# A change to a kernel

A Trainium2 kernel in raw Bass. Each change is traced through the code before it is run; then its result is given, and at the end why.

## The inputs

From the reference program:

~~~python
kernel_name = 'mk_early_fusion_d2_tok_img1024_r4_8a9f63'
~~~

The reference program's inputs, by name, type and shape:

~~~text
x: float32 [32, 3, 96, 96]
txt: float32 [32, 32, 256]
L0_tok_W: float32 [256, 768]
L0_tok_b: float32 [256]
L0_attn_Wq: float32 [256, 256]
L0_attn_bq: float32 [256]
L0_attn_Wk: float32 [256, 256]
L0_attn_bk: float32 [256]
L0_attn_Wv: float32 [256, 256]
L0_attn_bv: float32 [256]
L0_attn_Wo: float32 [256, 256]
L0_attn_bo: float32 [256]
L0_ffn_router_w: float32 [64, 256]
L0_ffn_e_bias: float32 [64]
L0_ffn_Wg: float32 [64, 256, 128]
L0_ffn_Wu: float32 [64, 256, 128]
L0_ffn_Wd: float32 [64, 128, 256]
L0_ffn_SWg: float32 [256, 256]
L0_ffn_SWu: float32 [256, 256]
L0_ffn_SWd: float32 [256, 256]
L1_attn_W_A: float32 [16, 256]
L1_attn_W_V: float32 [256, 256]
L1_attn_W_O: float32 [256, 256]
L1_attn_b_O: float32 [256]
L1_ffn_W1: float32 [8, 256, 1024]
L1_ffn_b1: float32 [8, 1024]
L1_ffn_W2: float32 [8, 1024, 256]
L1_ffn_b2: float32 [8, 256]
L1_ffn_Wr: float32 [256, 8]
L1_ffn_br: float32 [8]
~~~

## The kernel

This version passes the check below. Parts that the changes do not touch are left out, as marked.

~~~python
import concourse.bass as bass
from concourse import mybir
from contextlib import ExitStack
import numpy as np
P = 128
D = 256
DC = D // P
B = 32
NPATCH = 36
NTXT = 32
S = NPATCH + NTXT
T = B * S
NT = T // P
PIN = 768
PC = PIN // P
H = 16
HD = D // H
HC = H // DC
# ... lines 19 to 21 left out
E0, K0, I0 = 64, 8, 128
G0, KG = 8, 4
SCALE0 = 2.5
REPLACED = -3e38
E1, F1 = 8, 1024
# ... lines 27 to 45 left out
NDFT = 2 * S - 1
NF = S
# ... lines 48 to 67 left out
    turn = 2 * np.pi * (f * j % NDFT) / NDFT
# ... lines 69 to 105 left out
def early_fusion(nc, a, out, upto=99):
    ctx = ExitStack()
    with ctx:
        k = {}
        def sb(name, shape, dt=fp32, stack=ctx):
            return stack.enter_context(nc.sbuf_tensor(name, shape, dt))
# ... lines 112 to 114 left out
        _, at = constants()
        cst = sb("cst", [P, a["consts"].shape[1]])
        logit1 = sb("logit1", [P, NT, E1])
        late = dict(w_a=sb("late_w_a", [P, DC, H]), w_v=sb("late_w_v", [P, DC, D]), w_o=sb("late_w_o", [P, DC, D]),
                    b_o=sb("late_b_o", [P, D]), wr=sb("late_wr", [P, DC, E1]), br=sb("late_br", [P, E1]))
        late_weights = (sb("late_w1", [P, 2, DC, F1]), sb("late_w2", [P, 2, FC1, D]),
                        sb("late_b1", [P, 2, FC1]), sb("late_b2", [P, 2, D]))
        _, w2, b1, b2 = late_weights
# ... lines 123 to 126 left out
        k.update(out=out, stage_sems=[], h=h, xn=xn, xT=xT, cst=cst, sb=sb, logit1=logit1, late=late, attn=attn,
                 late_weights=late_weights, x_rows_1=x_rows_1, h_rows_1=h_rows_1)
# ... lines 129 to 144 left out
def ring_sems(nc, k, name, n):
    return sems(nc, k, name, " ".join(str(i) for i in range(n)))
# ... lines 147 to 150 left out
def embed_and_norm(nc, a, k):
# ... lines 152 to 155 left out
    BATCHES = list(zip([0] + ENDS[:-1], ENDS))
    with ExitStack() as st:
        sb = lambda n, s, d=fp32: k["sb"](n, s, d, st)
# ... lines 159 to 179 left out
        ident = k["const"]("ident")
# ... lines 181 to 213 left out
                def root(i):
                    lo, hi = BATCHES[i]
                    act.wait_ge(measured, hi)
                    nc.scalar.activation(std[:, lo:hi], mv[:, lo:hi, 1], ACT.Sqrt, bias=eps[:, 0:1]).then_inc(rooted, 1)
                def move_turned(i):
                    for t in range(*BATCHES[i]):
                        act.wait_ge(turned_back, t + 1)
                        nc.scalar.activation(xT[:, :, t * P:(t + 1) * P],
                                             pn[:, t % 3, 0:D].rearrange("p (c n) -> p c n", c=DC),
                                             ACT.Copy).then_inc(turn_moved, 1)
# ... lines 224 to 253 left out
                def turn(i):
                    pe.wait_ge(moved, (i + 1) * DC)
                    for t in range(*BATCHES[i]):
                        if t >= 3:
                            pe.wait_ge(placed, t - 2)
                        for c in range(DC):
                            mm = nc.tensor.transpose(pt[:, t % 3, c * P:(c + 1) * P],
                                                     hflat[:, c, t * P:(t + 1) * P], ident)
                        mm.then_inc(turned, 1)
# ... lines 263 to 301 left out
def window_attention(nc, a, k, m, aT, wo):
    h, xT = k["h"], k["xT"]
    ident = k["const"]("ident")
    NBLK = B // ABLK
    CB = ABLK * S
    TILE = 2 * HD
    BANK = HC // 2 * TILE + HD
    def head_cols(c, m):
        bank = 2 * c + m // (HC // 2)
        first = bank * BANK - bank % 2 * HD + m % (HC // 2) * TILE
        return slice(first, first + TILE)
    with ExitStack() as st:
        sb = lambda n, s, d=fp32: k["sb"](f"wa_{n}", s, d, st)
# ... lines 315 to 326 left out
        outs = sb("outs", [P, 2, S])
# ... lines 328 to 394 left out
                def project(w, m, cols):
                    for c in range(DC):
                        mm = nc.tensor.matmul(pjob[:, 0:CB], w[:, c, m * P:(m + 1) * P], cols(c),
                                              start=(c == 0), stop=(c == DC - 1))
                    mm.then_inc(jobs_done, 1)
# ... lines 400 to 417 left out
                def turn(unit, slot4, slot2, first):
                    pe.wait_ge(exped, unit + 1)
                    if not first:
                        pe.wait_ge(turn_moved, unit)
                    for hd in range(HC):
                        mm = nc.tensor.transpose(pturn[0:S, hd // 4, (hd % 4) * S:(hd % 4 + 1) * S],
                                                 probs[:, slot4, hd, :], ident[0:S, 0:S])
                    mm.then_inc(turned, 1)
# ... lines 426 to 476 left out
                def normalise(unit, slot, early=False):
                    dve.wait_ge(weighted, unit + 1)
                    nc.vector.reciprocal(invsum[:, slot, :], pout[:, S:2 * S]).then_inc(inverted, 1)
                    dve.wait_ge(inverted, unit + 1)
                    if not early:
                        dve.wait_ge(placed, unit - 1)
                    nc.vector.tensor_tensor(outs[:, slot, :], pout[:, 0:S], invsum[:, slot, :], ALU.mult)\
                        .then_inc(normalised, 1)
# ... lines 485 to 542 left out
                def move_turned(unit, slot):
                    act.wait_ge(turned, unit + 1)
                    nc.scalar.activation(four(probsT[:, slot, :, :]),
                                         pturn[0:S, :, 0:4 * S].rearrange("q g (m n) -> q g m n", n=S),
                                         ACT.Copy).then_inc(turn_moved, 1)
# ... lines 548 to 572 left out
def places(k, st, name, E, K, n_slots):
    sb = lambda n, s, d=fp32: k["sb"](f"{name}_{n}", s, d, st)
    return dict(
        E=E, K=K, n_slots=n_slots, token="token" if K == K0 else "token_1",
        chosen=sb("chosen", [P, NT, E]),
        chosen_b=sb("chosen_b", [P, NT, E], bf16),
        before_b=sb("before_b", [P, P], bf16),
# ... lines 580 to 638 left out
    full, half = r["full_below"][:, :], r["half_below"][:, :]
# ... lines 640 to 645 left out
    for lo, hi in HOT_PARTS:
# ... lines 647 to 653 left out
    for part, (lo, hi) in enumerate(HOT_PARTS):
# ... lines 655 to 659 left out
def count_places(nc, dve, link, r, pcount, ptotal, beyond, ranks_ready, totals_ready):
    E, K = r["E"], r["K"]
# ... lines 662 to 679 left out
    for t0, n, ap in banks(pcount, E):
        last = vt(r["rank"][:, t0:t0 + n, :], ap, wide(r["base"], n), ALU.add)
# ... lines 682 to 686 left out
    for t in range(NT):
        last = nc.vector.max(r["slot8"][:, t, :], r["rank"][:, t, :])
# ... lines 689 to 695 left out
def part_experts(nc, k, link, r, counted):
    E = r["E"]
# ... lines 698 to 705 left out
    full, half = r["full_below"][:, :], r["half_below"][:, :]
# ... lines 707 to 712 left out
        mm = nc.tensor.matmul(prow[:, q * P:(q + 1) * P], r["tile_expert"][:, q:q + 1], k["const"]("ident"),
                              start=True, stop=True)
# ... lines 715 to 721 left out
def attention_and_mixture_0(nc, a, k):
    with ExitStack() as st:
        sb = lambda n, s, d=fp32: k["sb"](f"m0_{n}", s, d, st)
# ... lines 725 to 731 left out
        with ExitStack() as js:
# ... lines 733 to 737 left out
            aT = jb("aT", [P, DC, T])
# ... lines 739 to 745 left out
def join_and_route(nc, k, m, r, aT, wo):
    h, xn, xT = k["h"], k["xn"], k["xT"]
    ident = k["const"]("ident")
# ... lines 749 to 751 left out
    BATCHES = [(0, 2), (2, 6), (6, 10), (10, 14), (14, NT)]
    batch_of = {t: n for n, (lo, hi) in enumerate(BATCHES) for t in range(lo, hi)}
    with ExitStack() as rs:
# ... lines 755 to 786 left out
        with nc.Block() as block:
# ... lines 788 to 796 left out
                nc.gpsimd.tensor_copy(r["before_b"][:, :], k["const"]("before")).then_inc(set_up, 1)
# ... lines 798 to 851 left out
            def _(pe):
                def project(t):
                    if t >= 2:
                        pe.wait_ge(added, t - 1)
                    for c in range(DC):
                        mm = nc.tensor.matmul(pproj[:, t % 2, 0:D], aT[:, c, t * P:(t + 1) * P], wo[:, c, :],
                                              start=(c == 0), stop=(c == DC - 1))
                    mm.then_inc(projected, 1)
                def turn(t):
                    pe.wait_ge(normed, t + 1)
                    if t >= 2:
                        pe.wait_ge(turn_moved, t - 1)
                    for c in range(DC):
                        mm = nc.tensor.transpose(pturn[:, t % 2, c * P:(c + 1) * P], xn[:, t, c * P:(c + 1) * P], ident)
                    mm.then_inc(turned, 1)
# ... lines 867 to 885 left out
                chosen_b, sums_b, ones_b = r["chosen_b"], r["sums_b"], r["ones_b"]
                def counts_within():
                    for t0, n, _ in banks(pcount, E0):
                        nc.tensor.matmul(pcount[:, t0 // 8, 0:n * E0], r["before_b"][:, :],
                                         chosen_b[:, t0:t0 + n, :].rearrange("p t e -> p (t e)"), start=True, stop=False)
                def counts_of_bank(bank):
                    for u in range(7):
                        t, n = bank * 8 + u, 7 - u
                        last = bank == 0 and u == 6
# ... lines 895 to 936 left out
            def _(dve):
# ... lines 938 to 943 left out
                def measure(t):
                    dve.wait_ge(stated, t + 1)
                    nc.vector.bn_aggr(mv[:, t, :], stats[:, t, :]).then_inc(measured, 1)
                def normalise(n):
                    lo, hi = BATCHES[n]
                    dve.wait_ge(rooted, n + 1)
                    nc.vector.reciprocal(rstd[:, lo:hi], std[:, lo:hi]).then_inc(inverted, 1)
                    dve.wait_ge(measured, hi)
                    dve.wait_ge(inverted, n + 1)
                    for t in range(lo, hi):
                        nc.vector.tensor_scalar(xn[:, t, :], h[:, t, :], mv[:, t, 0:1], rstd[:, t:t + 1],
                                                ALU.subtract, ALU.mult).then_inc(normed, 1)
# ... lines 956 to 999 left out
                for t in range(NT):
                    last = nc.vector.max(best8[:, t, :], biased[:, t, :])
                link(last)
                for t in range(NT):
                    last = nc.vector.match_replace(r["rank"][:, t, :], best8[:, t, :], biased[:, t, :], REPLACED)
                link(last)
                nc.vector.tensor_scalar(r["chosen_b"][:, :, :], r["rank"][:, :, :], REPLACED, None, ALU.is_equal)\
# ... lines 1007 to 1052 left out
        for kk in range(K0):
# ... lines 1054 to 1056 left out
def expert_tiles_0(nc, a, k, ids, tile_expert_row, x_rows, y_rows, r, coef, wt):
    ident = k["const"]("ident")
# ... lines 1059 to 1073 left out
    with ExitStack() as es:
        sb = lambda n, s, d=fp32: k["sb"](f"x0_{n}", s, d, es)
# ... lines 1076 to 1087 left out
        (indexed, gathers, turned, turn_moved, up_done, gated, hid_ready, down_done, down_moved, late_in, weighed) = sems(
            nc, k, "x0", "indexed gathers turned turn_moved up_done gated hid_ready down_done down_moved late_in weighed")
# ... lines 1090 to 1092 left out
        with nc.Block() as block:
# ... lines 1094 to 1100 left out
            def _(sp):
# ... lines 1102 to 1110 left out
                late = k["late"]
                for name in ("w_a", "w_v", "w_o", "wr"):
                    sp.dma_start(late[name][:, :, :], a[name]).then_inc(late_in, 16)
                sp.dma_start(late["b_o"][:, :], a["b_o"].broadcast_to([P, D])).then_inc(late_in, 16)
                sp.dma_start(late["br"][:, :], a["br"].broadcast_to([P, E1])).then_inc(late_in, 16)
# ... lines 1116 to 1144 left out
            def _(pe):
                def turn(n, s, bank):
                    pe.wait_ge(x_in[s], (n + 1) * 16)
                    for c in range(DC):
                        mm = nc.tensor.transpose(pturn[:, bank, c * P:(c + 1) * P], x[:, s, c * P:(c + 1) * P], ident)
                    mm.then_inc(turned, 1)
                def up(j, s, rnd, bank):
# ... lines 1152 to 1156 left out
                    for side, (lane, _) in enumerate(sides):
                        for m in range(2):
                            for c in range(DC):
                                at = c * P + side * wide
                                for rows in range(0, P, wide):
                                    first = (m * DC + c) * I0 + rows
# ... lines 1163 to 1193 left out
            def _(act):
                def move_turned(j, s, bank):
                    act.wait_ge(turned, j + 1)
                    nc.scalar.activation(xt[:, s, :], pturn[:, bank, 0:D], ACT.Copy).then_inc(turn_moved, 1)
# ... lines 1198 to 1220 left out
            def _(dve):
                def multiply(j, s, bank):
                    dve.wait_ge(gated, j + 1)
                    nc.vector.tensor_tensor(hid[:, s, :], gate[:, s, :], pup[:, bank, P:2 * P], ALU.mult)\
                        .then_inc(hid_ready, 1)
# ... lines 1226 to 1230 left out
                def choice_norm(part):
                    if part:
                        dve.wait_ge(weighed, part)
# ... lines 1234 to 1244 left out
                def choice_part(t, part):
                    dve.wait_ge(weighed, 4 + 3 * t + part)
# ... lines 1247 to 1275 left out
                for j in (SLOTS0 - 2, SLOTS0 - 1):
                    multiply(j, j % R, j % 3)
                    move_down(False, j - 2, (j - 2) % R, ROUNDS - 1)
                for j in (SLOTS0 - 2, SLOTS0 - 1):
                    move_down(False, j, j % R, ROUNDS - 1)
def roll_layer(nc, a, k, r, wt, y_rows, shared_up, shared_down):
    h, xn, xT, late, logit1 = k["h"], k["xn"], k["xT"], k["late"], k["logit1"]
    x_rows = k["x_rows_1"]
# ... lines 1284 to 1305 stand in the diff
        for kind, ts in (("in", tiles_in(i - 1)), ("out", tiles_out(i - 3))):
            turns += [(kind, t) for t in ts]
            if ts:
                batches.append((kind, ts[0]))
    turn_at = {key: n for n, key in enumerate(turns)}
    batch_at = {key: n for n, key in enumerate(batches)}
    with ExitStack() as st:
        sb = lambda n, s, d=fp32: k["sb"](f"rl_{n}", s, d, st)
        idx = sb("idx", [P, NT * K0], u32)
        y = sb("y", [P, YR, K0, D])
        eps = sb("eps", [P, 1])
        stats, mv = (sb(n, [P, 2, NT, w]) for n, w in (("stats", 6), ("mv", 2)))
        std, rstd, shift = (sb(n, [P, 2, NT]) for n in ("std", "rstd", "shift"))
        z = sb("z", [H, GI, S])
        zpeak, zsum = sb("zpeak", [H, GI]), sb("zsum", [H, GI])
# ... lines 1321 to 1327 stand in the diff
        po = st.enter_context(nc.psum_tensor("rl_po", [P, 512], fp32))
        pt = st.enter_context(nc.psum_tensor("rl_pt", [P, 512], fp32))
# ... lines 1330 to 1336 stand in the diff
            nc, k, "rl", "indexed set_up added in_measured out_measured logged rooted scaled normed turned turn_moved z_done "
            "z_moved z_shifted exped z_normed z_turned zt_moved zf_done zf_moved v_done v_moved forwarded terms "
            "inverted out_moved projected proj_added logits rows_out chain")
        sh_up, sh_gated, sh_hid, sh_down, sh_added = sems(nc, k, "rl", "sh_up sh_gated sh_hid sh_down sh_added")
        SHARED = list(range(SHARED_EARLY, NT))
# ... lines 1342 to 1355 stand in the diff
                    for t in tiles_out(g):
                        sp.wait_ge(normed, turn_at["out", t] + 1)
                        sp.dma_start(x_rows[t * P:(t + 1) * P, :], xn[:, t, :]).then_inc(rows_out, 16)
                        sp.dma_start(k["h_rows_1"][t * P:(t + 1) * P, 0:D], h[:, t, :]).then_inc(rows_out, 16)
                sp.wait_ge(rows_out, 2 * NT * 16)
                sp.wait_ge(weights_in, 64)
            @block.gpsimd
            def _(pool):
# ... lines 1364 to 1411 stand in the diff
                    n = turn_at[kind, t]
                    pe.wait_ge(normed, n + 1)
                    if n:
                        pe.wait_ge(turn_moved, n)
                    for c in range(DC):
                        mm = nc.tensor.transpose(pt[:, c * P:(c + 1) * P], xn[:, t, c * P:(c + 1) * P], ident)
                    mm.then_inc(turned, 1)
                def mix_logits(g):
                    pe.wait_ge(turn_moved, turn_at["in", tiles_in(g)[-1]] + 1)
                    if g:
                        pe.wait_ge(zf_moved, g)
                    for c in range(DC):
# ... lines 1424 to 1445 stand in the diff
                    for b in range(GI):
                        mm = nc.tensor.transpose(pz[0:S, b * H:(b + 1) * H], z[:, b, :], ident[0:H, 0:H])
                    mm.then_inc(z_turned, 1)
                def forward_mix(g):
                    pe.wait_ge(zt_moved, g + 1)
                    for part in range(2):
# ... lines 1452 to 1498 stand in the diff
                        mm = nc.tensor.matmul(plog[:, t * E1:(t + 1) * E1], x4[:, t % 3, c * P:(c + 1) * P],
                                              late["wr"][:, c, :], start=(c == 0), stop=(c == DC - 1))
                    mm.then_inc(logits, 1)
                def shared_first(n):
# ... lines 1503 to 1509 left out
                    mm.then_inc(sh_up, 1)
                def shared_second(n):
                    pe.wait_ge(sh_hid, n + 1)
                    if n >= 2:
                        pe.wait_ge(sh_added, n - 1)
# ... lines 1515 to 1517 left out
                    mm.then_inc(sh_down, 1)
                for n in range(LATE + 2):
                    if n < LATE:
# ... lines 1521 to 1523 left out
                pe.wait_ge(sh_added, LATE)
                for i in range(STEPS):
                    g1, g2, g3 = i - 1, i - 2, i - 3
# ... lines 1527 to 1589 stand in the diff
                    if g:
# ... lines 1591 to 1601 stand in the diff
                    nc.scalar.activation(std[:, which, a:z], mv[:, which, a:z, 1], ACT.Ln, bias=eps[:, 0:1])\
                        .then_inc(logged, 1)
                    act.wait_ge(logged, batch_at[kind, ts[0]] + 1)
                    nc.scalar.activation(rstd[:, which, a:z], std[:, which, a:z], ACT.Exp, scale=-0.5).then_inc(rooted, 1)
                def normalise(kind, ts):
                    which = int(kind == "out")
                    act.wait_ge(scaled, batch_at[kind, ts[0]] + 1)
                    for t in ts:
                        nc.scalar.activation(xn[:, t, :], h[:, t, :], ACT.Identity, bias=shift[:, which, t:t + 1],
                                             scale=rstd[:, which, t:t + 1]).then_inc(normed, 1)
                def move_turned(kind, t):
                    act.wait_ge(turned, turn_at[kind, t] + 1)
                    if kind == "in":
                        nc.scalar.activation(xT[:, :, t * P:(t + 1) * P], pt[:, 0:D].rearrange("p (c n) -> p c n", c=DC),
                                             ACT.Copy).then_inc(turn_moved, 1)
                    else:
                        if t >= 3:
                            act.wait_ge(logits, t - 2)
                        nc.scalar.activation(x4[:, t % 3, :], pt[:, 0:D], ACT.Copy).then_inc(turn_moved, 1)
# ... lines 1621 to 1623 left out
                def move_mix_turned(g):
                    act.wait_ge(z_turned, g + 1)
                    nc.scalar.activation(zt[:, :, :].rearrange("s b m -> s (b m)"), pz[0:S, 0:GI * H], ACT.Copy)\
                        .then_inc(zt_moved, 1)
# ... lines 1628 to 1634 stand in the diff
                    act.wait_ge(sh_up, n + 1)
                    if n:
                        act.wait_ge(sh_hid, n)
                    nc.scalar.activation(sh_gate, pf[:, n % 3, 0:D], ACT.Silu).then_inc(sh_gated, 1)
                act.wait_ge(set_up, 1)
                tables = mybir.InstLoadActFuncSet(name=nc.get_next_instruction_name(), engine=mybir.EngineType.Activation,
                                                  act_func_set_id=LN_EXP_SET, ins=[], outs=[])
                nc.scalar.add_instruction(tables)
                for i in range(STEPS):
# ... lines 1644 to 1657 stand in the diff
                    for t in ins:
# ... lines 1659 to 1677 stand in the diff
            def _(dve):
                done = [0]
                def link(ins):
# ... lines 1681 to 1694 stand in the diff
                    nc.vector.bn_aggr(mv[:, which, t, :], stats[:, which, t, :])\
                        .then_inc(out_measured if which else in_measured, 1)
                def scale(kind, ts):
                    which, a, z = int(kind == "out"), ts[0], ts[-1] + 1
                    dve.wait_ge(rooted, batch_at[kind, a] + 1)
                    dve.wait_ge(out_measured if which else in_measured, z)
                    nc.vector.scalar_tensor_tensor(shift[:, which, a:z], mv[:, which, a:z, 0], -1.0, rstd[:, which, a:z],
                                                   ALU.mult, ALU.mult).then_inc(scaled, 1)
                def mix_shift(g):
                    dve.wait_ge(z_moved, g + 1)
                    link(nc.vector.tensor_reduce(zpeak[:, :], z[:, :, :], AX.X, ALU.max))
                    nc.vector.tensor_tensor(z[:, :, :], z[:, :, :], zpeak[:, :].unsqueeze(2).broadcast_to([H, GI, S]),
                                            ALU.subtract).then_inc(z_shifted, 1)
                def mix_norm(g):
                    dve.wait_ge(exped, g + 1)
                    link(nc.vector.tensor_reduce(zsum[:, :], z[:, :, :], AX.X, ALU.add))
# ... lines 1711 to 1735 stand in the diff
                        dve.wait_ge(sh_down, n - 1)
                    nc.vector.tensor_tensor(sh_hidden[:, n % 2, :], sh_gate, pf[:, n % 3, D:2 * D], ALU.mult).then_inc(sh_hid, 1)
                def shared_add(n):
# ... lines 1739 to 1788 stand in the diff
def mixture_1(nc, a, k):
    h = k["h"]
    with ExitStack() as st:
        sb = lambda n, s, d=fp32: k["sb"](f"m1_{n}", s, d, st)
# ... lines 1793 to 1798 left out
        r["chosen_b"] = sb("chosen_b", [P, NT, E1], bf16)
# ... lines 1800 to 1818 left out
        guessed_in = ring_sems(nc, k, "m1_guessed_in", LANES1)
        gate_out, = sems(nc, k, "m1", "gate_out")
        with ExitStack() as rs:
# ... lines 1822 to 1834 left out
            with nc.Block() as block:
# ... lines 1836 to 1871 left out
                def _(dve):
# ... lines 1873 to 1886 left out
                    vt(r["chosen_b"][:, :, :], order[:, :, :], wide(peak), ALU.is_equal).then_inc(chosen_ready, 1)
# ... lines 1888 to 1907 left out
def expert_tiles_1(nc, a, k, r, ids, ids_out, tile_expert_row, x_rows, w1, w2, guessed_in, gate_out):
    ident = k["const"]("ident")
    R = 2
    HB = 4
    PAIRED = LANES1 - 2
    def column(i):
        part = ORDER1[i][0][1]
# ... lines 1915 to 1917 left out
        for lane, part in sides:
# ... lines 1919 to 1921 left out
    with ExitStack() as es:
        sb = lambda n, s, d=fp32: k["sb"](f"x1_{n}", s, d, es)
# ... lines 1924 to 1932 left out
        (turned, turn_moved, up_done, hid_ready, down_done, down_moved, finished) = sems(
            nc, k, "x1", "turned turn_moved up_done hid_ready down_done down_moved finished")
        w1_in = ring_sems(nc, k, "x1_w1_in", LANES1)
        w2_in = ring_sems(nc, k, "x1_w2_in", LANES1)
        x_in = ring_sems(nc, k, "x1_x_in", R)
        h_in = ring_sems(nc, k, "x1_h_in", R)
        y_out = ring_sems(nc, k, "x1_y_out", R)
        with nc.Block() as block:
# ... lines 1941 to 2011 left out
            def _(pe):
                def turn(j):
                    s = j % R
                    pe.wait_ge(x_in[s], (j // R + 1) * 16)
                    if j >= R:
                        pe.wait_ge(turn_moved, j - R + 1)
                    for c in range(DC):
                        mm = nc.tensor.transpose(pturn[:, s, c * P:(c + 1) * P], x[:, s, c * P:(c + 1) * P], ident)
                    mm.then_inc(turned, 1)
                def up(j):
# ... lines 2022 to 2026 left out
                    for half in range(FC1 // HB):
                        if j >= R:
                            pe.wait_ge(hid_ready, (j - R) * 2 + half + 1)
                        for f in range(HB):
                            for side, (l, _) in enumerate(sides):
                                for c in range(DC):
                                    for rows in range(0, P, wide):
                                        first, to, at = (half * HB + f) * P + rows, f * P + side * wide, c * P + side * wide
# ... lines 2035 to 2145 left out
~~~

## The check

Each version is built for the chip and then run in the instruction-level simulator with its race detector on. The run must end, and the outputs must be finite and agree with the reference within bounds. A version can fail by a data race, a semaphore race, a deadlock, NaN or inf, wrong values, a read of memory that it has not written, or a refusal by the build. The simulator fills memory that was never written with NaN and refuses most reads of bytes that still belong to an earlier tile.

## Change 1, to the kernel above

~~~diff
--- before.py
+++ after.py
@@ -1284,22 +1284,19 @@
     ident = k["const"]("ident")
     fwd = [k["const"]("fwd_re"), k["const"]("fwd_im")]
     inv = [k["const"]("inv_re"), k["const"]("inv_neg"), k["const"]("inv_im"), k["const"]("inv_im")]
-    GI = 4
+    GI = 2
     NG = B // GI
     GC = GI * S
-    CP = 2 * S
     YR = 4
+    YH = K0 // 2
     def tiles_in(g):
         if not 0 <= g < NG:
             return []
-        return list(range(0 if g == 0 else 2 * g + 1, 2 * g + 3))
+        return [0, 1] if g == 0 else [g + 1]
     def tiles_out(g):
         if not 0 <= g < NG:
             return []
-        return list(range(2 * g, NT if g == NG - 1 else 2 * g + 2))
-    def pairs_out(g):
-        ts = tiles_out(g)
-        return [(ts[n] // 2, ts[n:n + 2]) for n in range(0, len(ts), 2)]
+        return [g, g + 1] if g == NG - 1 else [g]
     STEPS = NG + 3
     turns, batches = [], []
     for i in range(STEPS):
@@ -1321,7 +1318,7 @@
         zt = sb("zt", [S, GI, H])
         zf = sb("zf", [NF, 2, 2, GI, H])
         v = sb("v", [S, 2, GI, D])
-        term = sb("term", [NF, 2, 4, 2 * D])
+        term = sb("term", [NF, 2, 4, GI * D])
         aT = xT
         x4 = sb("x4", [P, 3, D])
         pz = st.enter_context(nc.psum_tensor("rl_pz", [P, 512], fp32))
@@ -1330,7 +1327,7 @@
         pr = st.enter_context(nc.psum_tensor("rl_pr", [P, 2, D], fp32))
         pv = st.enter_context(nc.psum_tensor("rl_pv", [P, 2, D], fp32))
         pf = st.enter_context(nc.psum_tensor("rl_pf", [P, 3, 512], fp32))
-        plog = po[:, GC:GC + NT * E1]
+        plog = po[:, DC * GC:DC * GC + NT * E1]
         (indexed, set_up, added, in_measured, out_measured, logged, rooted, scaled, normed, turned, turn_moved, z_done, z_moved,
          z_shifted, exped, z_normed, z_turned, zt_moved, zf_done, zf_moved, v_done, v_moved, forwarded, terms,
          inverted, out_moved, projected, proj_added, logits, rows_out, chain) = sems(
@@ -1342,14 +1339,14 @@
         LATE = len(SHARED)
         sh_gate, sh_hidden = x4[:, 0, :], x4[:, 1:3, :]
         sh_pdown = [pr[:, 0, :], pv[:, 0, :]]
-        y_in = ring_sems(nc, k, "rl_y_in", YR)
+        y_in = ring_sems(nc, k, "rl_y_in", 2 * YR)
         weights_in, = sems(nc, k, "rl", "weights_in")
         w1, w2, _, _ = k["late_weights"]
         with nc.Block() as block:
             @block.sync
             def _(sp):
                 for g in range(NG):
-                    if g == NG - 4:
+                    if g == NG - 8:
                         for s, e in enumerate(GUESSED[0:2]):
                             sp.dma_start(w1[:, s, :, :], a["w1"][e]).then_inc(weights_in, 16)
                             sp.dma_start(w2[:, s, :, :], a["w2"][e]).then_inc(weights_in, 16)
@@ -1364,48 +1361,14 @@
                 nc.gpsimd.tensor_copy(idx[:, :], r["slot"][:, :, :].rearrange("p t k -> p (t k)")).then_inc(indexed, 1)
                 nc.gpsimd.memset(eps[:, :], EPS).then_inc(set_up, 1)
                 pool.wait_ge(indexed, 1)
-                def first_half(g, kk):
-                    if kk == 1 and g >= 2:
-                        pool.wait_ge(projected, pairs_out(g - 2)[-1][0] + 1)
-                    elif kk == 3:
-                        pool.wait_ge(turned, turn_at["in", tiles_in(g)[-1]] + 1)
-                    elif kk == 4:
-                        pool.wait_ge(z_done, g + 1)
-                    elif kk == 5:
-                        pool.wait_ge(v_done, 2 * g + 1)
-                    elif kk == 7 and g >= 2:
-                        pool.wait_ge(turned, turn_at["out", tiles_out(g - 2)[-1]] + 1)
-                def second_half(g, kk):
-                    if kk == 1:
-                        pool.wait_ge(v_done, 2 * g)
-                    elif kk == 3 and g >= 2:
-                        pool.wait_ge(inverted, 2 * g - 3)
-                    elif kk == 5 and g >= 2:
-                        pool.wait_ge(inverted, 2 * g - 2)
-                    elif kk == 6:
-                        pool.wait_ge(z_turned, g)
-                paced = []
-                for n in range(LATE + 2):
-                    if n < LATE:
-                        paced.append((sh_up, n + 1))
-                    if n >= 2:
-                        paced.append((sh_down, n - 1))
                 for t in range(NT):
                     if t >= YR:
                         pool.wait_ge(added, (t - YR + 1) * K0)
                     for kk in range(K0):
                         n = t * K0 + kk
-                        if 1 <= n <= len(paced):
-                            pool.wait_ge(*paced[n - 1])
-                        if t >= YR:
-                            g = max(0, (t - YR - 1) // 2)
-                            if t - YR == tiles_in(g)[-1]:
-                                first_half(g, kk)
-                            elif g:
-                                second_half(g, kk)
                         nc.gpsimd.indirect_dma_start(y[:, t % YR, kk, :], None, y_rows,
                                                      bass.IndirectOffsetOnAxis(ap=idx[:, n:n + 1], axis=0))\
-                            .then_inc(y_in[t % YR], 16)
+                            .then_inc(y_in[t % YR * 2 + kk // YH], 16)
             @block.tensor
             def _(pe):
                 def turn(kind, t):
@@ -1424,22 +1387,21 @@
                         mm = nc.tensor.matmul(pz[0:H, 0:GC], late["w_a"][:, c, :], xT[:, c, g * GC:(g + 1) * GC],
                                               start=(c == 0), stop=(c == DC - 1))
                     mm.then_inc(z_done, 1)
-                def values(g, p):
-                    j = g * 2 + p
-                    if j:
-                        pe.wait_ge(v_moved, j)
-                    for b in range(2):
-                        n = j * 2 + b
+                def values(g):
+                    if g:
+                        pe.wait_ge(v_moved, g)
+                    for b in range(GI):
+                        n = g * GI + b
                         for c in range(DC):
                             mm = nc.tensor.matmul(pv[0:S, b, :], xT[:, c, n * S:(n + 1) * S], late["w_v"][:, c, :],
                                                   start=(c == 0), stop=(c == DC - 1))
                     mm.then_inc(v_done, 1)
-                def forward(g, p, part):
-                    n = (g * 2 + p) * 2 + part
-                    pe.wait_ge(v_moved, g * 2 + p + 1)
+                def forward(g, part):
+                    n = g * 2 + part
+                    pe.wait_ge(v_moved, g + 1)
                     if n >= 3:
                         pe.wait_ge(terms, 2 * (n - 2))
-                    nc.tensor.matmul(pf[0:NF, n % 3, :], fwd[part], v[:, g % 2, 2 * p:2 * p + 2, :].rearrange("s b n -> s (b n)"),
+                    nc.tensor.matmul(pf[0:NF, n % 3, :], fwd[part], v[:, g % 2, :, :].rearrange("s b n -> s (b n)"),
                                      start=True, stop=True).then_inc(forwarded, 1)
                 def turn_mix(g):
                     pe.wait_ge(z_normed, g + 1)
@@ -1452,47 +1414,39 @@
                         mm = nc.tensor.matmul(pz[0:NF, (1 + part) * GI * H:(2 + part) * GI * H], fwd[part],
                                               zt[:, :, :].rearrange("s b m -> s (b m)"), start=True, stop=True)
                     mm.then_inc(zf_done, 1)
-                def invert(g, p):
-                    j = g * 2 + p
-                    pe.wait_ge(terms, (j + 1) * 4)
-                    if j:
-                        pe.wait_ge(out_moved, j)
+                def invert(g):
+                    pe.wait_ge(terms, (g + 1) * 4)
+                    if g:
+                        pe.wait_ge(out_moved, g)
                     for c in range(DC):
-                        for b in range(2):
+                        for b in range(GI):
                             for i in range(4):
                                 for half in range(2):
                                     lo = b * D + c * P + half * (P // 2)
                                     mm = nc.tensor.matmul(
-                                        po[half * (P // 2):(half + 1) * (P // 2), (c * 2 + b) * S:(c * 2 + b + 1) * S],
-                                        term[:, j % 2, i, lo:lo + P // 2], inv[i], start=(i == 0), stop=(i == 3))
+                                        po[half * (P // 2):(half + 1) * (P // 2), (c * GI + b) * S:(c * GI + b + 1) * S],
+                                        term[:, g % 2, i, lo:lo + P // 2], inv[i], start=(i == 0), stop=(i == 3))
                     mm.then_inc(inverted, 1)
-                def project(g, m, ts):
-                    pe.wait_ge(out_moved, 2 * (g + 1))
-                    if m:
-                        pe.wait_ge(proj_added, m)
-                    for s, t in enumerate(ts):
+                def project(g):
+                    pe.wait_ge(out_moved, g + 1)
+                    if g:
+                        pe.wait_ge(proj_added, g)
+                    for s, t in enumerate(tiles_out(g)):
                         nc.tensor.matmul(pr[:, s, :], ident, late["b_o"][:, :], start=True, stop=False)
                         for c in range(DC):
                             mm = nc.tensor.matmul(pr[:, s, :], aT[:, c, t * P:(t + 1) * P], late["w_o"][:, c, :],
                                                   start=False, stop=(c == DC - 1))
                     mm.then_inc(projected, 1)
-                def fill(g, n):
-                    if 0 < g <= NG:
-                        pe.wait_ge(zf_moved, g)
+                filler = r["chosen_b"][:, :, :].rearrange("p t e -> p (t e)")[:, 0:512]
+                def fill_mix(g, n):
+                    pe.wait_ge(z_moved, g + 1)
                     for _ in range(n):
                         nc.tensor.matmul(pz[:, :], r["before_b"][:, :], filler, start=True, stop=True)
                 def fill_values(g, n):
-                    pe.wait_ge(v_moved, g * 2 + 2)
+                    pe.wait_ge(v_moved, g + 1)
                     for _ in range(n):
                         nc.tensor.matmul(pv[:, :, :].rearrange("p b n -> p (b n)"), r["before_b"][:, :], filler,
                                          start=True, stop=True)
-                def fill_mid(g, n):
-                    if not 0 <= g < NG:
-                        return fill(g, n)
-                    pe.wait_ge(z_moved, g + 1)
-                    for _ in range(n):
-                        nc.tensor.matmul(pz[:, :], r["before_b"][:, :], filler, start=True, stop=True)
-                filler = r["chosen_b"][:, :, :].rearrange("p t e -> p (t e)")[:, 0:512]
                 def choose(t):
                     pe.wait_ge(turn_moved, turn_at["out", t] + 1)
                     for c in range(DC):
@@ -1527,63 +1481,33 @@
                     has1, has2 = 0 <= g1 < NG, 0 <= g2 < NG
                     outs = tiles_out(g3)
                     if has2:
-                        forward(g2, 0, 0)
-                        forward(g2, 0, 1)
-                        forward(g2, 1, 0)
+                        forward(g2, 0)
+                        forward(g2, 1)
                     for t in tiles_in(g1):
                         turn("in", t)
-                        fill(g1, 1)
                     if has1:
-                        fill(g1, 1)
                         mix_logits(g1)
-                        values(g1, 0)
+                        values(g1)
                     if has2:
-                        forward(g2, 1, 1)
-                    if has2 and not has1:
-                        fill(g2 + 1, 8)
-                        invert(g2, 0)
-                        fill(g2 + 1, 4)
-                        invert(g2, 1)
-                        fill(g2 + 1, 2)
-                        for m, ts in pairs_out(g2):
-                            project(g2, m, ts)
-                        for t in outs:
-                            turn("out", t)
-                            fill(g2 + 1, 1)
-                        for t in outs:
-                            choose(t)
-                        fill(g2 + 1, 8)
-                        continue
+                        invert(g2)
                     for t in outs:
                         turn("out", t)
-                        fill_mid(g1, 1)
                     if has1:
-                        values(g1, 1)
+                        fill_mix(g1, 2)
+                        fill_values(g1, 2)
+                    if has2:
+                        project(g2)
                     for t in outs:
                         choose(t)
-                    fill_mid(g1, 2)
-                    if has2:
-                        invert(g2, 0)
-                    if has1:
-                        fill_mid(g1, 2)
-                        fill_values(g1, 2)
-                    if has2:
-                        invert(g2, 1)
-                        fill_values(g1, 2)
                     if has1:
                         turn_mix(g1)
-                    for m, ts in pairs_out(g2):
-                        project(g2, m, ts)
-                    if has1:
-                        fill_values(g1, 2)
+                        fill_values(g1, 1)
                         forward_mix(g1)
-                        fill_values(g1, 2)
             @block.scalar
             def _(act):
-                def move_out(g, p):
-                    j = g * 2 + p
-                    act.wait_ge(inverted, j + 1)
-                    nc.scalar.activation(aT[:, :, j * CP:(j + 1) * CP], po[:, 0:DC * CP].rearrange("p (c n) -> p c n", c=DC),
+                def move_out(g):
+                    act.wait_ge(inverted, g + 1)
+                    nc.scalar.activation(aT[:, :, g * GC:(g + 1) * GC], po[:, 0:DC * GC].rearrange("p (c n) -> p c n", c=DC),
                                          ACT.Copy).then_inc(out_moved, 1)
                 def move_mix(g):
                     act.wait_ge(z_done, g + 1)
@@ -1591,11 +1515,11 @@
                         act.wait_ge(z_turned, g)
                     nc.scalar.activation(z[:, :, :].rearrange("m b s -> m (b s)"), pz[0:H, 0:GC], ACT.Copy,
                                          scale=float(HD) ** -0.5).then_inc(z_moved, 1)
-                def move_values(g, p):
+                def move_values(g):
                     if g >= 2:
-                        act.wait_ge(forwarded, (g - 1) * 4)
-                    act.wait_ge(v_done, g * 2 + p + 1)
-                    nc.scalar.activation(v[:, g % 2, 2 * p:2 * p + 2, :], pv[0:S, :, :], ACT.Copy).then_inc(v_moved, 1)
+                        act.wait_ge(forwarded, (g - 1) * 2)
+                    act.wait_ge(v_done, g + 1)
+                    nc.scalar.activation(v[:, g % 2, :, :], pv[0:S, :, :], ACT.Copy).then_inc(v_moved, 1)
                 def root(kind, ts):
                     which, a, z = int(kind == "out"), ts[0], ts[-1] + 1
                     act.wait_ge(out_measured if which else in_measured, z)
@@ -1628,7 +1552,7 @@
                 def move_mix_forwarded(g):
                     act.wait_ge(zf_done, g + 1)
                     if g >= 2:
-                        act.wait_ge(terms, (g - 1) * 8)
+                        act.wait_ge(terms, (g - 1) * 4)
                     nc.scalar.activation(zf[:, g % 2, :, :, :].rearrange("f r b m -> f (r b m)"), pz[0:NF, GI * H:3 * GI * H],
                                          ACT.Copy).then_inc(zf_moved, 1)
                 for n in range(LATE):
@@ -1644,14 +1568,6 @@
                     g1, g2, g3 = i - 1, i - 2, i - 3
                     has1, has2 = 0 <= g1 < NG, 0 <= g2 < NG
                     ins, outs = tiles_in(g1), tiles_out(g3)
-                    if has2 and not has1:
-                        move_out(g2, 0)
-                        move_out(g2, 1)
-                        root("out", outs)
-                        normalise("out", outs)
-                        for t in outs:
-                            move_turned("out", t)
-                        continue
                     if ins:
                         root("in", ins)
                         normalise("in", ins)
@@ -1659,19 +1575,18 @@
                         move_turned("in", t)
                     if outs:
                         root("out", outs)
+                    if has1:
+                        move_mix(g1)
+                    if outs:
                         normalise("out", outs)
                     if has1:
-                        move_mix(g1)
-                        move_values(g1, 0)
+                        move_values(g1)
+                    if has2:
+                        move_out(g2)
                     for t in outs:
                         move_turned("out", t)
                     if has1:
-                        move_values(g1, 1)
                         exp(g1)
-                    if has2:
-                        move_out(g2, 0)
-                        move_out(g2, 1)
-                    if has1:
                         move_mix_turned(g1)
                         move_mix_forwarded(g1)
             @block.vector
@@ -1681,14 +1596,17 @@
                     done[0] += 1
                     ins.then_inc(chain, 1)
                     dve.wait_ge(chain, done[0])
-                def combine(t):
-                    dve.wait_ge(y_in[t % YR], (t // YR + 1) * K0 * 16)
-                    for kk in range(K0):
+                def combine(t, first, last):
+                    for kk in range(first, last):
+                        if kk % YH == 0:
+                            dve.wait_ge(y_in[t % YR * 2 + kk // YH], (t // YR + 1) * YH * 16)
                         if kk:
                             dve.wait_ge(added, t * K0 + kk)
                         nc.vector.scalar_tensor_tensor(h[:, t, :], y[:, t % YR, kk, :], wt[:, t, kk:kk + 1], h[:, t, :],
                                                        ALU.mult, ALU.add).then_inc(added, 1)
+                def measure_in(t):
                     dve.wait_ge(added, (t + 1) * K0)
+                    measure("in", t)
                 def measure(kind, t):
                     which = int(kind == "out")
                     link(nc.vector.bn_stats(stats[:, which, t, :], h[:, t, :]))
@@ -1711,25 +1629,25 @@
                     link(nc.vector.reciprocal(zsum[:, :], zsum[:, :]))
                     nc.vector.tensor_tensor(z[:, :, :], z[:, :, :], zsum[:, :].unsqueeze(2).broadcast_to([H, GI, S]),
                                             ALU.mult).then_inc(z_normed, 1)
-                def add_projected(m, ts):
-                    dve.wait_ge(projected, m + 1)
+                def add_projected(g):
+                    ts = tiles_out(g)
+                    dve.wait_ge(projected, g + 1)
                     dve.wait_ge(normed, turn_at["in", ts[-1]] + 1)
                     nc.vector.tensor_tensor(h[:, ts[0]:ts[-1] + 1, :], h[:, ts[0]:ts[-1] + 1, :], pr[:, 0:len(ts), :],
                                             ALU.add).then_inc(proj_added, 1)
-                def multiply(g, p):
-                    j = g * 2 + p
-                    s = j % 2
+                def multiply(g):
+                    s = g % 2
                     dve.wait_ge(zf_moved, g + 1)
-                    if j >= 2:
-                        dve.wait_ge(inverted, j - 1)
+                    if g >= 2:
+                        dve.wait_ge(inverted, g - 1)
                     for i, part, zpart in ((0, 0, 0), (2, 0, 1), (1, 1, 1), (3, 1, 0)):
-                        n = j * 2 + part
+                        n = g * 2 + part
                         dve.wait_ge(forwarded, n + 1)
-                        weights = zf[:, g % 2, zpart, 2 * p:2 * p + 2, :].rearrange("f b m -> f (b m)")
-                        mm = nc.vector.tensor_tensor(term[:, s, i, :].rearrange("f (m n) -> f m n", n=HD),
-                                                     pf[0:NF, n % 3, :].rearrange("f (m n) -> f m n", n=HD),
-                                                     weights.unsqueeze(2).broadcast_to([NF, 2 * H, HD]), ALU.mult)
-                        mm.then_inc(terms, 1)
+                        weights = zf[:, g % 2, zpart, :, :].rearrange("f b m -> f (b m)")
+                        nc.vector.tensor_tensor(term[:, s, i, :].rearrange("f (m n) -> f m n", n=HD),
+                                                pf[0:NF, n % 3, :].rearrange("f (m n) -> f m n", n=HD),
+                                                weights.unsqueeze(2).broadcast_to([NF, GI * H, HD]), ALU.mult)\
+                            .then_inc(terms, 1)
                 def shared_hidden(n):
                     dve.wait_ge(sh_gated, n + 1)
                     if n >= 2:
@@ -1739,50 +1657,43 @@
                     t = SHARED[n]
                     dve.wait_ge(sh_down, n + 1)
                     nc.vector.tensor_tensor(h[:, t, :], h[:, t, :], sh_pdown[n % 2], ALU.add).then_inc(sh_added, 1)
-                def shared(first, last):
-                    for n in range(first, last):
-                        if n < LATE:
-                            shared_hidden(n)
-                        if 0 <= n - 2 < LATE:
-                            shared_add(n - 2)
+                for n in range(LATE + 2):
+                    if n < LATE:
+                        shared_hidden(n)
+                    if n >= 2:
+                        shared_add(n - 2)
+                    if n in (7, 8):
+                        combine(0, (n - 7) * 3, (n - 7) * 3 + 3)
+                dve.wait_ge(sh_added, LATE)
+                combine(0, 6, K0)
+                measure_in(0)
                 for i in range(STEPS):
                     g1, g2, g3 = i - 1, i - 2, i - 3
                     has1, has2 = 0 <= g1 < NG, 0 <= g2 < NG
-                    outs, now = tiles_out(g3), tiles_in(i)
+                    outs = tiles_out(g3)
+                    now = tiles_in(i)[-1:]
+                    if outs:
+                        add_projected(g3)
                     if has1:
                         scale("in", tiles_in(g1))
-                    for m, ts in pairs_out(g3):
-                        add_projected(m, ts)
-                    if has2 and not has1:
-                        multiply(g2, 0)
-                        multiply(g2, 1)
-                        for t in outs:
-                            dve.wait_ge(proj_added, t // 2 + 1)
-                            measure("out", t)
-                        scale("out", outs)
-                        continue
                     for t in outs:
-                        dve.wait_ge(proj_added, t // 2 + 1)
+                        dve.wait_ge(proj_added, g3 + 1)
                         measure("out", t)
                     if has2:
-                        multiply(g2, 0)
+                        multiply(g2)
                     if outs:
                         scale("out", outs)
-                    if i == 0:
-                        shared(0, LATE + 2)
-                        dve.wait_ge(sh_added, LATE)
-                    for t in now[:-1]:
-                        combine(t)
-                        measure("in", t)
+                    for t in now:
+                        combine(t, 0, YH)
                     if has1:
                         mix_shift(g1)
-                    if has2:
-                        multiply(g2, 1)
+                    for t in now:
+                        combine(t, YH, YH + 2)
                     if has1:
                         mix_norm(g1)
-                    for t in now[-1:]:
-                        combine(t)
-                        measure("in", t)
+                    for t in now:
+                        combine(t, YH + 2, K0)
+                        measure_in(t)
                 dve.wait_ge(logits, NT)
                 link(nc.vector.tensor_tensor(logit1[:, :, :], plog.rearrange("p (t e) -> p t e", e=E1),
                                              late["br"][:, :].unsqueeze(1).broadcast_to([P, NT, E1]), ALU.add))
~~~

### Trace

1. Hunks in diff order.
- Constants: `GI` 4→2, so NG = 16, GC = 136; `CP` goes, `YH = 4` comes; `tiles_in`, `tiles_out` are rewritten, `pairs_out` removed; STEPS = 19.
- `term` last dimension is `GI * D`; `plog` starts at `DC * GC`.
- `y_in` grows to 8 semaphores; the weight prefetch moves to `NG - 8`.
- gpsimd: all pacing waits removed; the gather increments `y_in[t % YR * 2 + kk // YH]`.
- PE: `values`, `forward`, `invert`, `project` lose their pair argument; fills change; step order changes.
- ACT: `move_out`, `move_values`, `move_mix_forwarded` counts and step order.
- DVE: split `combine`, new `measure_in`, `add_projected`, `multiply`, step order.

2. Tile cover. Group g needs columns up to 136g+135. That column's tile is g+1 while 8g+135 < 256, which holds through g = 15 (255). g=0 gives [0,1], g=7 gives [8], g=15 gives [16]; all 17 tiles appear once. Outputs: tile g needs columns to 128g+127, below 136(g+1); g=15 takes 15 and 16, ending at column 2175 = 136·16−1. Cover is exact.

3. `aT = xT` aliasing. Does `move_out(g2)` destroy columns still to be read, or does a later input tile overwrite results? `move_out(g)` writes 136g..136g+135; `mix_logits(g)` and `values(g)` read them one step earlier on PE, before `invert(g)`, whose increment `act.wait_ge(inverted, g + 1)` awaits, and matmuls complete in program order. Input tile g1+1 starts at 128(g1+1); results then reach 136·g1. At g1=15: 2048 against 2040, no overlap. `mix_logits(g1-1)` read to 136·g1 as well, so the write of the tile clears it. `project(g2-1)` reads below 128·g2, under 136·g2.

4. Shapes. `term` is 2·256 = 512 wide as before; `pf` slot 512 = `v[:, g % 2, :, :]` flattened 2·256. `term` viewed with HD = 16 gives 32 = GI·H weights. `po` columns (c·2+b)·68 end at 272; `plog` covers 272..407 of 512. `pz`: logits 0..135, turned 0..31, forwarded 32..95, and `move_mix_forwarded` copies 32..95 in order (r b m). z, zt, zf, v shrink, so space does not grow.

5. The `po` bank holds `plog` too. Could `choose` write while ACT reads `po`? PE order is `invert(g2)`, turns, `project(g2)` with `pe.wait_ge(out_moved, g + 1)`, then `choose`. The ACT read has ended. At i=18 no invert is pending and `out_moved` has already reached 16. The next `invert` waits `out_moved, g`. The final DVE read waits `logits, NT`. A `first_mm` of `choose` clears bits across the bank, but no accumulation is open; inside `invert` the two halves sit in different quadrants, which the Trainium skill's PSUM page calls independent groups.

6. The `pf` ring: forward n = 2g+part, slot n%3, waits `terms, 2 * (n - 2)`. For n=3 that is 2: the two products of forward 0 in `multiply(0)`, whose order is part 0, 0, 1, 1. For n=4: 4, forward 1 used. n=31: 58 = all products through forward 28. Correct. `term` slot g%2: `inverted, g - 1` means inverts 0..g−2 ended. `zf` slot: `terms, (g - 1) * 4` covers multiplies 0..g−2. `v` slot: `forwarded, (g - 1) * 2` covers forwards of groups 0..g−2.

7. Fills. `fill_mix` overwrites all of `pz` after `z_moved, g + 1`, so the logits have been copied; `turn_mix` then writes afresh and the next `mix_logits` waits `zf_moved, g`. `fill_values` waits `v_moved, g + 1`; the last one writes only `pv`, not the `pz` cells that `forward_mix` uses. `values(g)` waits `v_moved, g` and starts with `start=(c == 0)`. `filler` is now assigned before its uses, from `chosen_b`, written in the routing block.

8. Gathers and the removed waits. Removed waits named `projected`, `turned`, `z_done`, `v_done`, `inverted`, `z_turned`, `sh_up`, `sh_down`. Did any guard `y`? The gather writes only `y[:, t % YR, kk, :]`, and reuse is guarded by `pool.wait_ge(added, (t - YR + 1) * K0)`. Tile 4 waits 8, tile 16 waits 104 (tiles 0..12). Each semaphore gets 4·16 = 64 per tile; `combine` waits (t//4+1)·64, i.e. 64 for t=0, 320 for t=16. Only full totals are awaited, and the next tile's increments on that semaphore cannot begin until the former tile's `added` count is complete, so no other increments can meet the wait.

9. `combine` pieces. Tile 0: (0,3), (3,6), (6,8); the second-half wait falls at kk=4. Loop tiles: (0,4), (4,6), (6,8). `added` waits t·8+kk follow the issue order 0,1,..,16. Does the n in (7, 8) branch always run? It needs LATE ≥ 7; `SHARED_EARLY` is on a left-out line, so this is not settled. With a smaller LATE, `combine(0, 6, K0)` would wait for 6 with nothing issued. Nothing printed indicates such a value.

10. Could `combine(0, ...)` race with `shared_add` on h? If tile 0 were in SHARED, `shared_add(0)` comes at n=2; `shared_add(2)` waits `sh_down, 3`, and PE's `shared_second(2)` waits `sh_added, 1`, so the write has completed before n=7. Other tiles follow `dve.wait_ge(sh_added, LATE)`.

11. Deadlock, middle step i=8 (g1=7, g2=6, g3=5). DVE `add_projected(5)` needs `projected` 6, issued by PE in step 7. `scale("in")` needs ACT `root`, fed by `measure_in(8)` of step 7. PE `forward(6,·)` needs `v_moved` 7 and `terms` 20 and 22: multiplies 0..4 complete plus half of `multiply(5)`, step 7. Then turns in, `mix_logits`, `values`. DVE measures out, `multiply(6)` gets the forwards and `zf_moved` 7 from step 7, then scales out. ACT: `move_mix`, `normalise("out")` after scale, `move_values`, `move_out(6)` after `invert(6)` on `terms` 28, then `move_turned`, whose PE turn follows `invert`. DVE `mix_shift` needs `move_mix`, earlier on ACT; `exp` then `mix_norm`. PE's `project(6)` needs `proj_added` 6, at the DVE step's start. `turn_mix` needs `z_normed`. No backward edge.

12. Ends. i=1: `scale("in")` waits `in_measured` 2: tile 0 before the loop, tile 1 in step 0 (`[-1:]`). i=17: PE runs `forward(15)`, `invert`, turn out 14, `project(15)` into two `pr` slots, `choose(14)`. i=18: tiles 15, 16; ACT's `logits, t - 2` needs 13 and 14, and 15 exist. Turn and batch orders (in, then out) equal those on PE, ACT and DVE. ACT doing `move_mix` between `root` and `normalise` changes no batch count.

13. h and xn. `add_projected` waits `normed` for the last tile's input turn, so ACT has read h. `normalise("out")` rewrites `xn` after `scaled`, behind `projected`, behind PE's input turn. SP waits `normed` for each output tile and then 34·16.

14. Weighing. No printed line breaks. The riskiest new access is the in-place `aT` write beside the 8-column-per-group drift, closed by 2048 > 2040 and `act.wait_ge(inverted, g + 1)`. The left-out `SHARED_EARLY` is the chief unknown, along with the total of semaphores. A pass is forecast.

Verdict before the run: it passes the check (chance of passing: 86 in 100).

### Result

The version passed the check. It also gave the right result on a Trainium2 chip.

## Why change 1 passed

A near version failed with a data race:

~~~text
PsumBankConflict: PSUM bank conflict (core 0): DVE READ(rl_pr) and the earlier PE WRITE(rl_pr) both use PSUM bank 3, partitions 0-31, and nothing orders them: the earlier instruction is PE instruction #5028 and engine DVE is only synchronized with PE instructions through #5025.
Prior Instruction I-12734 :  PE Matmult out=[dt.float32@rl_pr_set:[[512, 128], [1, 256]]] in=[dt.float32@late_w_o_set+256:[[512, 128], [1, 256]], dt.float32@xT_set+4224:[[4352, 128], [1, 128]]] start_tensor_calc=False stop_tensor_calc=True tile_size=(128, 128) tile_position=(0, 0)  update:S[rl_projected]++1
[cut]
~~~

From that version to this one:

~~~diff
--- before.py
+++ after.py
@@ -1428,12 +1428,13 @@
                                         term[:, g % 2, i, lo:lo + P // 2], inv[i], start=(i == 0), stop=(i == 3))
                     mm.then_inc(inverted, 1)
-                def project(g, t):
+                def project(g):
                     pe.wait_ge(out_moved, g + 1)
-                    if t >= 2:
-                        pe.wait_ge(proj_added, t - 1)
-                    nc.tensor.matmul(pr[:, t % 2, :], ident, late["b_o"][:, :], start=True, stop=False)
-                    for c in range(DC):
-                        mm = nc.tensor.matmul(pr[:, t % 2, :], aT[:, c, t * P:(t + 1) * P], late["w_o"][:, c, :],
-                                              start=False, stop=(c == DC - 1))
+                    if g:
+                        pe.wait_ge(proj_added, g)
+                    for s, t in enumerate(tiles_out(g)):
+                        nc.tensor.matmul(pr[:, s, :], ident, late["b_o"][:, :], start=True, stop=False)
+                        for c in range(DC):
+                            mm = nc.tensor.matmul(pr[:, s, :], aT[:, c, t * P:(t + 1) * P], late["w_o"][:, c, :],
+                                                  start=False, stop=(c == DC - 1))
                     mm.then_inc(projected, 1)
                 filler = r["chosen_b"][:, :, :].rearrange("p t e -> p (t e)")[:, 0:512]
@@ -1494,10 +1495,9 @@
                     if has1:
                         fill_mix(g1, 2)
+                        fill_values(g1, 2)
+                    if has2:
+                        project(g2)
                     for t in outs:
                         choose(t)
-                    if has1:
-                        fill_values(g1, 2)
-                    for t in tiles_out(g2):
-                        project(g2, t)
                     if has1:
                         turn_mix(g1)
@@ -1630,8 +1630,10 @@
                     nc.vector.tensor_tensor(z[:, :, :], z[:, :, :], zsum[:, :].unsqueeze(2).broadcast_to([H, GI, S]),
                                             ALU.mult).then_inc(z_normed, 1)
-                def add_projected(t):
-                    dve.wait_ge(projected, t + 1)
-                    dve.wait_ge(normed, turn_at["in", t] + 1)
-                    nc.vector.tensor_tensor(h[:, t, :], h[:, t, :], pr[:, t % 2, :], ALU.add).then_inc(proj_added, 1)
+                def add_projected(g):
+                    ts = tiles_out(g)
+                    dve.wait_ge(projected, g + 1)
+                    dve.wait_ge(normed, turn_at["in", ts[-1]] + 1)
+                    nc.vector.tensor_tensor(h[:, ts[0]:ts[-1] + 1, :], h[:, ts[0]:ts[-1] + 1, :], pr[:, 0:len(ts), :],
+                                            ALU.add).then_inc(proj_added, 1)
                 def multiply(g):
                     s = g % 2
@@ -1671,10 +1673,10 @@
                     outs = tiles_out(g3)
                     now = tiles_in(i)[-1:]
-                    for t in outs:
-                        add_projected(t)
+                    if outs:
+                        add_projected(g3)
                     if has1:
                         scale("in", tiles_in(g1))
                     for t in outs:
-                        dve.wait_ge(proj_added, t + 1)
+                        dve.wait_ge(proj_added, g3 + 1)
                         measure("out", t)
                     if has2:
~~~

`rl_pr` holds `[P, 2, D]` fp32, 2·256·4 = 2048 bytes per partition: exactly one PSUM bank. Its two slots are therefore no double buffer across engines. The PSUM page states the deciding rule: two engines must not use one bank × quadrant at once, even on different bytes. The message applies it to bank 3, partitions 0-31.

The near version incremented `projected` per tile and waited only `pe.wait_ge(proj_added, t - 1)`, which covers tile t−2. The blamed write reads `xT_set+4224` = 2176 + 16·128, so it is tile 16, c = 1. Each tile takes three matmuls, so #5028 ends tile 16 and #5025 ends tile 15. The DVE read is very likely `add_projected(15)`, still able to run while PE filled the other slot.

Only group 15 projects two tiles back to back. In earlier groups `invert(g2)` waits for `terms` from `multiply(g2)`, which DVE runs after the previous add (and after `dve.wait_ge(proj_added, t + 1)`).

This version writes all of a group's tiles, increments `projected` once after the last matmul, and adds both slots in one DVE instruction. `pe.wait_ge(proj_added, g)` holds back the next group. PE and DVE thus alternate on the bank, as the original kernel's pairs did.

The trace in hindsight. The forecast was right. Steps 11 and 12 came nearest: `project(6)` waits `proj_added` 6, and `project(15)` fills "two `pr` slots". They never asked whether both slots share a bank, so the riskiest place was closed only as a deadlock question; step 14 named the `aT` drift instead.

Step 9 is false in one case: "would wait for 6 with nothing issued". At LATE = 6, n reaches 7, so `combine(0, 0, 3)` has issued three adds; the wait for 6 would still not be met. Step 9 turned on the left-out `SHARED_EARLY`, while step 10 holds for either value; the pass settles that LATE suffices and that the semaphore total fits.

To carry over. When a change splits a producer's increment per slot of a PSUM tile, compute whether the slots share a 2 KiB bank × quadrant; if they do, each write and each access of the other engine to any slot must be ordered, for example by a wait of the writer for that access or of the reader for that write, with the group that handles two tiles checked separately.
